# Adaptive-norm block with selective state-space scan and mixture of experts

A Trainium2 kernel in raw Bass, and a series of changes to it. Each change is traced through the code, then its result is given.

The kernel takes the tokens in 8 chunks of 512 and runs 10 software-pipelined steps; step `number` prepares chunk `number + 1`, scans chunk `number`, does the head of chunk `number - 1` and the 13 expert tiles of chunk `number - 2`. The tensor engine spreads state rows and router weights through a two-bank ring and runs the expert input matmuls through one `p3_bank` and one `p1_bank`. The vector engine runs the 16 scans per chunk and the products in `hidden` and `weigh`, the scalar engine makes decays and activations, GPSIMD multiplies and sums the states, and the sync engine moves data by DMA. Expert inputs pass from `p3_bank` to two `u3` slots, chosen by `j % 2`. Only counted semaphores order the engines, and `Chunk.count` turns a chunk and a position within it into the value to wait for.

## The inputs

The reference program's inputs, by name, type and shape:

~~~text
L0_attn_x: float32 [4, 1024, 128]
L0_attn_conv_w: float32 [128, 1, 4]
L0_attn_conv_b: float32 [128]
L0_attn_x_proj_dt_w: float32 [64, 128]
L0_attn_dt_proj_w: float32 [128, 64]
L0_attn_dt_proj_b: float32 [128]
L0_attn_B_proj_w: float32 [16, 128]
L0_attn_C_proj_w: float32 [16, 128]
L0_attn_A_log: float32 [128, 16]
L0_attn_D_param: float32 [128]
L0_ffn_gate_w: float32 [8, 128]
L0_ffn_gate_b: float32 [8]
L0_ffn_w1: float32 [8, 128, 176]
L0_ffn_b1: float32 [8, 176]
L0_ffn_w3: float32 [8, 128, 176]
L0_ffn_b3: float32 [8, 176]
L0_ffn_w2: float32 [8, 176, 128]
L0_ffn_b2: float32 [8, 128]
L0_ffn_sw1: float32 [128, 176]
L0_ffn_sb1: float32 [176]
L0_ffn_sw3: float32 [128, 176]
L0_ffn_sb3: float32 [176]
L0_ffn_sw2: float32 [176, 128]
L0_ffn_sb2: float32 [128]
L0_c: float32 [4, 128]
L0_wmod: float32 [128, 768]
~~~

## The kernel

This version passes the check below. Parts that the changes do not touch are left out, as marked.

~~~python
from contextlib import ExitStack
import concourse.bass as bass
from concourse import mybir
ALU = mybir.AluOpType
ACT = mybir.ActivationFunctionType
AX = mybir.AxisListType
F32 = mybir.dt.float32
BF16 = mybir.dt.bfloat16
U32 = mybir.dt.uint32
F32R = mybir.dt.float32r
HIGH_BITS = 0xFFFFF000
P = 128
CH = 512
SUB = CH // P
NB = 4
L = 1024
NCH = NB * L // CH
NS = 16
TAPS = 4
R = 64
E = 8
H = 176
HR = E * H
HA = HR + H
JR = HR // P
JA = -(-HA // P)
LAST = HA - (JA - 1) * P
EPS = 1e-5
HRING = 4
HP = 3
assert HR % P == 0
def width(j):
    return P if j < JA - 1 else LAST
class Chunk:
    def __init__(self, off, i=None, mult=0):
        self.off, self.i, self.mult = off, i, mult
        self.par = off % 2
    def plus(self, d):
        return Chunk(self.off + d, self.i, self.mult)
    def count(self, per, extra):
        v = self.off * per + extra
        return v if self.i is None else self.i * (self.mult * per) + v
EARLY = 8
SLOT_STATES = {1: 8, 3: 9, 5: 10, 7: 11, 9: 12, 10: 13, 11: 14, 12: 15}
assert EARLY + len(SLOT_STATES) == NS
DECAYS_0, DECAYS_1, DECAYS_2 = 4, 7, 14
AT_HT, AT_CONV, AT_SILU, AT_ENDS, AT_SPLIT, AT_SOFT, AT_MID = 3, 3, 7, 8, 9, 10, 11
ROUTER_STAGES = 14
STEPS = NCH + 2
def ring_order(number):
    scan, experts = number < NCH, number >= 2
    out = [("N", n) for n in range(EARLY)] if scan else []
    for slot in range(1, JA + 1):
        if experts and slot <= JR:
            out.append(("R", slot - 1))
        if scan and slot in SLOT_STATES:
            out.append(("N", SLOT_STATES[slot]))
    return out
def ring_start(number):
    return sum(len(ring_order(n)) for n in range(number))
def adaln_kernel(nc, x, conv_w, conv_b, xdt_w, dt_w, dt_b, b_w, c_w, a_log, d_par, gate_w, gate_b,
                 w1, b1, w3, b3, w2, b2, sw1, sb1, sw3, sb3, sw2, sb2, cond, wmod, out):
    x_tok = x.rearrange("b (k s p) d -> (b k) p s d", p=P, s=SUB)
    out_tok = out.rearrange("b (k s p) d -> (b k) p s d", p=P, s=SUB)
    c_dram = nc.dram_tensor("c_scratch", (2, NS, CH), F32).ap()
    with ExitStack() as ctx:
        def sb(name, shape, dt=F32):
            return ctx.enter_context(nc.sbuf_tensor(name, shape, dt))
        def bank(name, dt=F32):
            return ctx.enter_context(nc.psum_tensor(name, [P, CH], dt))
        def sem(name):
            return ctx.enter_context(nc.semaphore(name))
# ... lines 73 to 75 left out
        w3_lo = sb("w3_lo", [P, HA], F32R)
        w2_sb = sb("w2_sb", [P, JA, P])
        vec_rows = sb("vec_rows", [32, P])
        vec = sb("vec", [P, 32])
        B1, B3, CONVB, DPAR, DTB, SB2 = 0, JA, 2 * JA, 2 * JA + 1, 2 * JA + 2, 2 * JA + 3
        proj_rows = sb("proj_rows", [2 * NS + E, P])
        proj_t = sb("proj_t", [P, 2 * NS + E])
# ... lines 83 to 178 left out
        misc_t = misc[:, :].rearrange("p (s d) -> p s d", s=SUB)
        names = """w_in wr_in w2_in wm_in vz x_in ones_set id_set idb_set selz sel_s selp sel_e iota_set halo_set
        vecT vec_ready projT proj_ready bcw_ready cond_ready condT condt_ready dtT dtt_ready stepw_ps stepw_ready
        mod_ps mod_ready mod_a mod_b mods_ready aexp_ready aneg_ready b2_a b2_b b2_c b2_ready modp_set modm_set modt_set modg_set
        st1 mv1 ve1 r1 nt1 rstd1 xn1 xnT1 ht_ready halo conv_step conv_ready xc_ready zdt_ready zdt_abs zdt_used
        eneg_ready eone_ready lone_ready lzero_ready miss_ready dt_ready u_ready bcp_ready bhi_ready crow_ready
        brest_ready bmid_ready b_ready c_dram_in decay_ready
        bb_ready ub_done scan_done carry_done cmul acc_step acc_ready
        x_used x2_ready x2_done diag_set mods_b st2 mv2 ve2 r2 nt2 rstd2 xn2 xnT2 h2_ready hh_ready h2s_ready whi_ready wsplit_ready half_set base_ready lg_ready nmax_ready ls_ready
        ge_ready gsum_ready grec_ready score_ready biased_ready top_ready topi_ready topf_ready hot_ready hots_ready
        rw_ready rwh_ready rwr_ready rwm_ready r3_ready rwT_ready rwt_ready
        p3_ready u3_done p1_ready z_done s_done rwb_ready hg_done w2_done v2_ready out_ps out_ready
        st_out"""
        S = {n: sem(n) for n in names.split()}
        (w_in, wr_in, w2_in, wm_in, vz, x_in, ones_set, id_set, idb_set, selz, sel_s, selp, sel_e, iota_set,
         halo_set, vecT, vec_ready, projT, proj_ready, bcw_ready, cond_ready, condT, condt_ready, dtT, dtt_ready,
         stepw_ps, stepw_ready, mod_ps, mod_ready, mod_a, mod_b, mods_ready, aexp_ready, aneg_ready, b2_a, b2_b,
         b2_c, b2_ready, modp_set, modm_set, modt_set, modg_set, st1, mv1, ve1, r1, nt1, rstd1, xn1, xnT1, ht_ready, halo, conv_step,
         conv_ready, xc_ready, zdt_ready, zdt_abs, zdt_used, eneg_ready, eone_ready, lone_ready, lzero_ready, miss_ready,
         dt_ready, u_ready, bcp_ready, bhi_ready, crow_ready, brest_ready, bmid_ready, b_ready,
         c_dram_in, decay_ready, bb_ready, ub_done, scan_done, carry_done, cmul, acc_step, acc_ready,
         x_used, x2_ready, x2_done, diag_set, mods_b, st2, mv2, ve2, r2, nt2, rstd2, xn2, xnT2, h2_ready, hh_ready, h2s_ready, whi_ready, wsplit_ready, half_set, base_ready, lg_ready, nmax_ready,
         ls_ready, ge_ready, gsum_ready, grec_ready, score_ready, biased_ready, top_ready, topi_ready, topf_ready,
         hot_ready, hots_ready, rw_ready, rwh_ready, rwr_ready, rwm_ready, r3_ready, rwT_ready, rwt_ready,
         p3_ready, u3_done, p1_ready, z_done, s_done, rwb_ready, hg_done, w2_done, v2_ready, out_ps,
         out_ready, st_out) = S.values()
        c_in = [sem(f"c_in{g}") for g in range(4)]
        block = ctx.enter_context(nc.Block())
        def alone(eng):
            eng.nop(nofuse=True)
        def run(eng, step):
            step(0, Chunk(0))
            step(1, Chunk(1))
            with eng.Fori(0, (NCH - 4) // 2) as i:
                step(2, Chunk(2, i, 2))
                step(3, Chunk(3, i, 2))
            for number in range(NCH - 2, STEPS):
                step(number, Chunk(number))
        def stages(number):
            return number < NCH - 1, number < NCH, 1 <= number <= NCH, number >= 2
        @block.sync
        def _(sp):
            def rows(dst, src, s):
                sp.dma_start(dst, src).then_inc(s, 16)
            def one(v):
                return v.rearrange("(a n) -> a n", a=1)
# ... lines 225 to 227 left out
            rows(vec_rows[B1 + JR:B1 + JR + 1, :], one(sb1)[:, 0:P], wr_in)
            rows(vec_rows[B1 + JR + 1:B1 + JA, 0:LAST], one(sb1)[:, P:H], wr_in)
            rows(vec_rows[B3:B3 + JR, :], b3.rearrange("e h -> (e h)").rearrange("(k p) -> k p", p=P), wr_in)
            rows(vec_rows[B3 + JR:B3 + JR + 1, :], one(sb3)[:, 0:P], wr_in)
            rows(vec_rows[B3 + JR + 1:B3 + JA, 0:LAST], one(sb3)[:, P:H], wr_in)
            rows(vec_rows[CONVB:CONVB + 1, :], one(conv_b), wr_in)
            rows(vec_rows[DPAR:DPAR + 1, :], one(d_par), wr_in)
# ... lines 235 to 239 left out
            rows(w3_all[:, HR:HA], sw3, w_in)
            rows(w2_sb[:, 0:JR, :], w2.rearrange("e h d -> (e h) d").rearrange("(k p) d -> p k d", p=P), w2_in)
            rows(w2_sb[:, JR, :], sw2[0:P, :], w2_in)
            rows(w2_sb[0:LAST, JR + 1, :], sw2[P:H, :], w2_in)
            def load_x(k):
                if k.i is not None or k.off >= 2:
                    sp.wait_ge(x_used, k.plus(-2).count(1, 1))
                    alone(sp)
                num = k.off if k.i is None else k.i * k.mult + k.off
                sp.dma_start(x_sb[:, k.par, :, :], x_tok[num]).then_inc(x_in, 16)
            def save_c(k):
                sp.wait_ge(crow_ready, k.count(1, 1))
                sp.dma_start(c_dram[k.par], c_rows[NS:2 * NS, :]).then_inc(c_dram_in, 16)
                sp.wait_ge(c_dram_in, k.count(16, 16))
                alone(sp)
            def spread_c(k, g):
                if k.i is not None or k.off:
                    sp.wait_ge(cmul, k.count(NS, 4 * g + 4 - NS))
                src = c_dram[k.par, 4 * g:4 * g + 4, :].rearrange("(a n) t -> a n t", a=1)
                sp.dma_start(c_all[:, 4 * g:4 * g + 4, :], src.broadcast_to([P, 4, CH])).then_inc(c_in[g], 16)
# ... lines 260 to 270 left out
            def step(number, c):
                prep, scan, head, experts = stages(number)
                if prep:
                    load_x(c.plus(1))
                    save_c(c.plus(1))
                    for g in range(4):
                        spread_c(c.plus(1), g)
                if experts:
                    store(c.plus(-2))
            run(sp, step)
        @block.gpsimd
        def _(pool):
# ... lines 283 to 304 left out
            flat = sel_expert[:, :, :].rearrange("r j m -> r (j m)")
            pool.tensor_tensor(flat, sel_part[:, 0, :], sel_part[:, 1, :], ALU.add).then_inc(sel_e, 1)
            pool.wait_ge(sel_e, 1)
            pool.tensor_tensor(flat, flat, sel_part[:, 2, :], ALU.add).then_inc(sel_e, 1)
            pool.memset(half[:, :], -0.5).then_inc(half_set, 1)
            pool.iota(iota_f[:, :], [[1, E]], base=0, channel_multiplier=0,
                      allow_small_or_imprecise_dtypes=True).then_inc(iota_set, 1)
            def state(k, n):
                if n == 1 and (k.i is not None or k.off):
                    pool.wait_ge(acc_step, k.count(NS - 1, 0))
                pool.wait_ge(scan_done, k.count(NS, n + 1))
                if n % 4 == 0:
                    pool.wait_ge(c_in[n // 4], k.count(16, 16))
                h = h_s[:, n % HRING, :]
                if k.par == 0:
                    alone(pool)
                    pool.tensor_copy(carry[:, n:n + 1], h[:, CH - 1:CH]).then_inc(carry_done, 1)
                dst = acc[:, k.par, :] if n == 0 else hc[:, n % 2, :]
                if n >= 3:
                    pool.wait_ge(acc_step, k.count(NS - 1, n - 2))
                pool.tensor_tensor(dst, h, c_all[:, n, :], ALU.mult).then_inc(cmul, 1)
            def add(k, n):
                pool.wait_ge(cmul, k.count(NS, n + 1))
                if n >= 2:
                    pool.wait_ge(acc_step, k.count(NS - 1, n - 1))
                a = acc[:, k.par, :]
                pool.tensor_tensor(a, a, hc[:, n % 2, :], ALU.add).then_inc(acc_step, 1)
            def rsqrt_start(k, which, ve_sem, r_sem):
                pool.wait_ge(ve_sem, k.count(1, 1))
                pool.tensor_tensor(r0[:, which, :], ve[:, which, :], half[:, :], ALU.pow).then_inc(r_sem, 1)
            pool.wait_ge(half_set, 1)
            rsqrt_start(Chunk(0), 0, ve1, r1)
            def step(number, c):
                prep, scan, head, experts = stages(number)
                for n in range(NS):
                    if scan:
                        state(c, n)
                        if n >= 2:
                            add(c, n - 1)
                    if n == 1 and head:
                        rsqrt_start(c.plus(-1), 1, ve2, r2)
                    if n == 3 and prep:
# ... lines 347 to 351 left out
        def _(act):
# ... lines 353 to 368 left out
            def load_table(func):
                return act.activation(probe[:, :], some, func)
            def modulate_prep(k):
                act.wait_ge(xnT1, k.count(1, 1))
                act.wait_ge(modp_set, (k.off // 2 + 1) if k.i is None else k.i + k.off // 2 + 1)
                act.activation(h_t[:, k.par, TAPS - 1:], misc[:, :], ACT.Identity, bias=mod_prep[:, 0:1],
                               scale=mod_prep[:, 1:2]).then_inc(ht_ready, 1)
            def conv_silu(k):
                act.wait_ge(conv_ready, k.count(1, 1))
                act.activation(xc[:, k.par, :], cv[:, 1, :], ACT.Silu, bias=vec[:, CONVB:CONVB + 1])\
                   .then_inc(xc_ready, 1)
            def softplus_ends(k):
                bias = vec[:, DTB:DTB + 1]
                act.wait_ge(zdt_ready, k.count(1, 1))
                act.activation(z_abs[:, :], misc[:, :], ACT.Abs, bias=bias).then_inc(zdt_abs, 1)
                act.activation(z_pos[:, :], misc[:, :], ACT.Relu, bias=bias).then_inc(zdt_used, 1)
# ... lines 385 to 391 left out
            def split_high(k):
                act.wait_ge(bcp_ready, k.count(1, 1))
                act.activation(b_split[:, k.par, :], misc[0:96, :], ACT.Copy).then_inc(bhi_ready, 1)
                act.activation(c_rows[:, :], misc[0:32, :], ACT.Copy).then_inc(crow_ready, 1)
            def split_mid(k):
                act.wait_ge(brest_ready, k.count(1, 1))
                for lo, hi in ((32, 64), (64, 96)):
                    act.activation(b_split[lo:hi, k.par, :], b_rest[lo:hi, :], ACT.Copy).then_inc(bmid_ready, 1)
            def decays(k, first, end):
                if first == 0:
                    act.wait_ge(dt_ready, k.count(1, 1))
                    if k.i is None and k.off == 0:
                        act.wait_ge(mod_ps, 1)
                        act.wait_ge(sel_e, 2)
                for n in range(first, end):
                    if k.i is not None or k.off:
                        act.wait_ge(scan_done, k.count(NS, n + 1 - NS))
                    act.activation(decay[:, n, :], dt_sb[:, :], ACT.Exp, scale=a_neg[:, n:n + 1])\
                       .then_inc(decay_ready, 1)
            def u3_tile(k, j):
                m = width(j)
                act.wait_ge(p3_ready, k.count(JA, j + 1))
                if j >= 2:
                    act.wait_ge(z_done, k.count(JA, j - 1))
                act.activation(u3[0:m, j % 2, :], p3_bank[0:m, :], ACT.Identity, bias=vec[0:m, B3 + j:B3 + j + 1])\
                   .then_inc(u3_done, 1)
            def silu_tile(k, j):
                m = width(j)
                act.wait_ge(z_done, k.count(JA, j + 1))
                if j < JR:
                    dst = s_sb[0:m, j % 2, :]
                    if j >= 2:
                        act.wait_ge(hg_done, k.count(JR, j - 1))
                else:
                    dst = hg[0:m, j % HP, :]
                    act.wait_ge(w2_done, k.count(JA, j - HP + 1))
                act.activation(dst, z_sb[0:m, j % 2, :], ACT.Silu).then_inc(s_done, 1)
            act.wait_ge(aneg_ready, 1)
            some = vec[:, 0:1]
            act.wait_ge(vec_ready, 1)
            modulate_prep(Chunk(0))
            conv_silu(Chunk(0))
            softplus_ends(Chunk(0))
            split_high(Chunk(0))
            split_mid(Chunk(0))
            softplus(Chunk(0))
            def step(number, c):
                prep, scan, head, experts = stages(number)
                f, g, p = c.plus(-2), c.plus(-1), c.plus(1)
                if scan:
                    decays(c, DECAYS_0 if number else 0, DECAYS_1)
                if experts:
                    u3_tile(f, 0)
                if head:
                    act.wait_ge(x2_ready, g.count(1, 1))
                    act.wait_ge(st2, g.count(1, 1))
                    act.activation(x2[:, g.par, :], misc[:, :], ACT.Copy).then_inc(x2_done, 1)
                if experts:
                    u3_tile(f, 1)
                if scan:
                    decays(c, DECAYS_1, DECAYS_2)
                if head:
                    act.wait_ge(modm_set, (g.off // 2 + 1) if g.i is None else g.i + g.off // 2 + 1)
                    act.wait_ge(xnT2, g.count(1, 1))
                    act.activation(h2_t[:, :], misc[:, :], ACT.Identity, bias=mod_head[:, 0:1],
                                   scale=mod_head[:, 1:2]).then_inc(h2_ready, 1)
                if scan:
                    decays(c, DECAYS_2, NS)
                load_table(ACT.Silu)
                for slot in range(1, JA + 1):
                    if experts:
                        if 2 <= slot < JA:
                            u3_tile(f, slot)
                        silu_tile(f, slot - 1)
                    if prep:
                        if slot == AT_HT:
                            modulate_prep(p)
                        if slot == AT_SILU:
                            conv_silu(p)
                        if slot == AT_ENDS:
                            softplus_ends(p)
                        if slot == AT_SPLIT:
                            split_high(p)
                    if slot == AT_SOFT and head:
                        act.wait_ge(ls_ready, g.count(1, 1))
                        act.activation(ge[:, :, :], ls[:, :, :], ACT.Exp).then_inc(ge_ready, 1)
                    if slot == AT_SOFT and prep:
                        softplus(p)
                    if slot == AT_MID and prep:
                        split_mid(p)
                if number == 0:
                    load_table(ACT.Exp).then_inc(out_ready, 1)
                if experts:
                    act.wait_ge(w2_done, f.count(JA, JA))
                    act.activation(v2, y_bank[:, :], ACT.Identity, bias=mod_tail[:, 1:2],
                                   scale=mod_tail[:, 0:1]).then_inc(v2_ready, 1)
                if prep:
                    decays(p, 0, 2)
                if experts:
                    act.wait_ge(out_ps, f.count(1, 1))
                    if number >= NCH:
                        act.wait_ge(st_out, 16 * (number - 3))
                    act.activation(o_sb[:, f.par, :], misc[:, :], ACT.Copy).then_inc(out_ready, 1)
                if prep:
                    decays(p, 2, DECAYS_0)
                if head:
                    act.wait_ge(rwT_ready, g.count(1, 1))
                    act.activation(rw_t[:, g.par, :], y_bank[0:3 * E, :], ACT.Copy).then_inc(rwt_ready, 1)
            run(act, step)
        @block.tensor
        def _(pe):
            pe.wait_ge(id_set, 1)
            pe.wait_ge(wm_in, 16 * 13)
            pe.transpose(misc[:, 0:2 * NS + E], proj_rows[:, :], ident[0:2 * NS + E, 0:2 * NS + E])\
              .then_inc(projT, 1)
            pe.transpose(p3_bank[0:R, 0:P], dt_rows[:, :], ident[:, :]).then_inc(dtT, 1)
            pe.wait_ge(cond_ready, 1)
            pe.transpose(in_bank[0][:, 0:NB], cond_act[:, :], ident[0:NB, 0:NB]).then_inc(condT, 1)
            pe.wait_ge(wr_in, 16 * 10)
            pe.transpose(bc_bank[0][:, 0:32], vec_rows[:, :], ident[0:32, 0:32]).then_inc(vecT, 1)
# ... lines 512 to 523 left out
            def tok_to_feat(src):
                for s in range(SUB):
                    mm = pe.transpose(misc[:, s * P:(s + 1) * P], src[:, s, :], ident[:, :])
                return mm
            def add_transposed(src, diag, last):
                for s in range(SUB):
                    mm = pe.matmul(misc[:, s * P:(s + 1) * P], src[:, s * P:(s + 1) * P], diag,
                                   start=False, stop=last and s == SUB - 1)
                return mm
            def step_sizes(k):
                pe.wait_ge(xc_ready, k.count(1, 1))
                pe.wait_ge(ht_ready, k.count(1, 1))
                pe.matmul(misc[:, :], step_w[:, :], xc[:, k.par, :], start=True, stop=True).then_inc(zdt_ready, 1)
            def bc_proj(k):
                pe.wait_ge(zdt_used, k.count(1, 1))
                pe.wait_ge(zdt_abs, k.count(1, 1))
                pe.matmul(misc[0:96, :], bc_w[:, :, :].rearrange("p a n -> p (a n)"), xc[:, k.par, :],
                          start=True, stop=True).then_inc(bcp_ready, 1)
# ... lines 542 to 546 left out
            def first_states(k, number):
                order = ring_order(number) if number >= 0 else []
                pe.wait_ge(b_ready, k.count(1, 1))
                for n in range(2):
                    if order:
                        assert order[n - 2][0] == "N"
                        pe.wait_ge(ub_done, k.plus(-1).count(NS, order[n - 2][1] + 1))
                    pe.matmul(bc_bank[(ring_start(number + 1) + n) % 2][:, :], sel_state[:, n, :],
                              b_split[:, k.par, :], start=True, stop=True).then_inc(bb_ready, 1)
            first_states(Chunk(0), -1)
            def step(number, c):
                prep, scan, head, experts = stages(number)
                f, g, p = c.plus(-2), c.plus(-1), c.plus(1)
                order = ring_order(number)
                before = ring_order(number - 1) if number else []
                start = ring_start(number)
                def ring(kind, n):
                    q = order.index((kind, n))
                    back = 1 if q < 2 else 0
                    if number or not back:
                        kind0, n0 = before[q - 2] if back else order[q - 2]
                        if kind0 == "N":
                            pe.wait_ge(ub_done, c.plus(-back).count(NS, n0 + 1))
                        else:
                            pe.wait_ge(hg_done, f.plus(-back).count(JR, n0 + 1))
                    return bc_bank[(start + q) % 2]
                def state(n):
                    if not scan:
                        return
                    to = ring("N", n)
                    pe.matmul(to[:, :], sel_state[:, n, :], b_split[:, c.par, :], start=True, stop=True)\
                      .then_inc(bb_ready, 1)
                def weight(j):
                    pe.matmul(ring("R", j)[:, :], sel_expert[:, j, :], rw_t[:, f.par, :], start=True, stop=True)\
                      .then_inc(rwb_ready, 1)
                def experts_in(j):
                    m = width(j)
                    if j:
                        pe.wait_ge(u3_done, f.count(JA, j))
                    for hi, lo, to, done in ((w3_hi, w3_lo, p3_bank, p3_ready), (w1_hi, w1_lo, p1_bank, p1_ready)):
                        if j and done is p1_ready:
                            pe.wait_ge(z_done, f.count(JA, j))
                        cols = slice(j * P, j * P + m)
                        pe.matmul(to[0:m, :], hi[:, cols], h2_hi[:, f.par, :], start=True, stop=False)
                        pe.matmul(to[0:m, :], hi[:, cols], h2_lo[:, f.par, :], start=False, stop=False)
                        pe.matmul(to[0:m, :], lo[:, cols], h2_hi[:, f.par, :], start=False, stop=True)\
                          .then_inc(done, 1)
                def experts_out(j):
                    m = width(j)
                    if j < JR:
                        pe.wait_ge(hg_done, f.count(JR, j + 1))
                    else:
                        pe.wait_ge(s_done, f.count(JA, j + 1))
                    pe.matmul(y_bank[:, :], w2_sb[0:m, j, :], hg[0:m, j % HP, :], start=(j == 0),
                              stop=(j == JA - 1)).then_inc(w2_done, 1)
                if head:
                    pe.wait_ge(diag_set, (g.off // 2 + 1) if g.i is None else g.i + g.off // 2 + 1)
                    pe.wait_ge(out_ready, f.count(1, 1) if number > 1 else 1)
                    pe.matmul(misc[:, :], ident[:, :], x_sb[:, g.par, :, :].rearrange("p s d -> p (s d)"),
                              start=True, stop=False).then_inc(x_used, 1)
                    add_transposed(xc[:, g.par, :], gate_diag[:, 1, :], False)
                state(2)
                if experts:
                    if number == 2:
                        pe.wait_ge(wsplit_ready, 2)
                        pe.wait_ge(w2_in, 16 * 3)
                        pe.wait_ge(sel_e, 2)
                        pe.wait_ge(b2_ready, 1)
                    pe.wait_ge(h2s_ready, f.count(1, 1))
                    experts_in(0)
                state(3)
                if head:
                    pe.wait_ge(acc_step, g.count(NS - 1, NS - 1))
                    add_transposed(acc[:, g.par, :], gate_diag[:, 0, :], True).then_inc(x2_ready, 1)
                if experts:
                    experts_in(1)
                state(4)
                state(5)
                if head:
                    pe.wait_ge(xn2, g.count(1, 1))
                    pe.wait_ge(x2_done, g.count(1, 1))
                    tok_to_feat(xn[:, 1, :, :]).then_inc(xnT2, 1)
                for n in range(6, EARLY):
                    state(n)
                if head:
                    pe.wait_ge(h2_ready, g.count(1, 1))
                    for s in range(SUB):
                        mm = pe.matmul(misc[:, s * E:(s + 1) * E], h2_t[:, s * P:(s + 1) * P],
                                       proj_t[:, 2 * NS:2 * NS + E], start=True, stop=True)
                    mm.then_inc(lg_ready, 1)
                for slot in range(1, JA + 1):
                    if experts:
                        if 2 <= slot < JA:
                            experts_in(slot)
                        if slot <= JR:
                            if slot == 1:
                                pe.wait_ge(rwt_ready, f.count(1, 1))
                            weight(slot - 1)
                    if slot in SLOT_STATES:
                        state(SLOT_STATES[slot])
                    if experts:
                        if slot >= 2:
                            experts_out(slot - 2)
                        if slot == 3:
                            for q in range(3):
                                pe.matmul(y_bank[:, :], b2_part[:, q, :], rw_t[:, f.par, :], start=False, stop=False)
                    if prep:
                        if slot == AT_HT - 1:
                            pe.wait_ge(xn1, p.count(1, 1))
                            if head:
                                pe.wait_ge(ls_ready, g.count(1, 1))
                            else:
                                pe.wait_ge(brest_ready, p.count(1, 0))
                                pe.wait_ge(crow_ready, p.count(1, 0))
                            tok_to_feat(xn[:, 0, :, :]).then_inc(xnT1, 1)
                        if slot == AT_SILU:
                            step_sizes(p)
                        if slot == AT_ENDS:
                            bc_proj(p)
                if experts:
                    if prep:
                        pe.wait_ge(brest_ready, p.count(1, 1))
                        pe.wait_ge(crow_ready, p.count(1, 1))
                    elif not head:
                        pe.wait_ge(out_ready, f.count(1, 1))
                    pe.matmul(misc[:, :], ident[:, :], x2[:, f.par, :], start=True, stop=False)
                    experts_out(JA - 1)
                if prep:
                    first_states(p, number)
                if experts:
                    pe.wait_ge(v2_ready, f.count(1, 1))
                    add_transposed(v2, ident[:, :], True).then_inc(out_ps, 1)
                if head:
                    pe.wait_ge(r3_ready, g.count(1, 1))
                    for s in range(SUB):
                        mm = pe.matmul(y_bank[0:3 * E, s * P:(s + 1) * P],
                                       rw_part[:, s, :, :].rearrange("p a e -> p (a e)"), ident_b[:, :],
                                       start=True, stop=True)
                    mm.then_inc(rwT_ready, 1)
            run(pe, step)
        @block.vector
        def _(dve):
            dve.memset(vec_rows[:, :], 0.0).then_inc(vz, 1)
            dve.memset(h_t[:, 0, 0:TAPS - 1], 0.0).then_inc(halo_set, 1)
            dve.wait_ge(projT, 1)
            dve.tensor_copy(proj_t[:, :], misc[:, 0:2 * NS + E]).then_inc(proj_ready, 1)
            dve.wait_ge(dtT, 1)
            dve.tensor_copy(dt_t[:, :], p3_bank[0:R, 0:P]).then_inc(dtt_ready, 1)
            dve.wait_ge(condT, 1)
            dve.tensor_copy(cond_t[:, :], in_bank[0][:, 0:NB]).then_inc(condt_ready, 1)
            dve.wait_ge(vecT, 1)
# ... lines 698 to 738 left out
            dve.wait_ge(b2_c, 1)
            dve.tensor_tensor(b2_part[:, 2, :], b2_rest[:, :], b2_part[:, 1, :], ALU.subtract).then_inc(b2_ready, 1)
            dve.wait_ge(iota_set, 1)
            def moments(k, which, src, s_stats, s_mv, s_ve):
# ... lines 743 to 767 left out
            def prep_moments(k):
                dve.wait_ge(x_in, k.count(16, 16))
                moments(k, 0, x_sb[:, k.par, :, :], st1, mv1, ve1)
            def prep_normalise(k):
                normalise(k, 0, x_sb[:, k.par, :, :], r1, nt1, rstd1, xn1)
# ... lines 773 to 786 left out
            def step_miss(k):
                dve.wait_ge(eone_ready, k.count(1, 1))
                dve.scalar_tensor_tensor(miss, e_one, 1.0, e_neg[:, :], ALU.subtract, ALU.subtract)\
                   .then_inc(miss_ready, 1)
            def step_base(k):
                dve.wait_ge(miss_ready, k.count(1, 1))
                dve.tensor_tensor(z_pos[:, :], z_pos[:, :], miss, ALU.subtract).then_inc(base_ready, 1)
# ... lines 794 to 802 left out
            def scan_input(k):
                dve.wait_ge(dt_ready, k.count(1, 1))
                dve.tensor_tensor(u_sb[:, k.par, :], dt_sb[:, :], xc[:, k.par, :], ALU.mult).then_inc(u_ready, 1)
            def b_remainder(k):
                dve.wait_ge(bhi_ready, k.count(1, 1))
                dve.wait_ge(crow_ready, k.count(1, 1))
                dve.tensor_tensor(b_rest[:, :], misc[0:96, :], b_split[:, k.par, :], ALU.subtract)\
                   .then_inc(brest_ready, 1)
            def b_low(k):
                dve.wait_ge(bmid_ready, k.count(2, 2))
                low = b_split[64:96, k.par, :]
                dve.tensor_tensor(low, b_rest[64:96, :], low, ALU.subtract).then_inc(b_ready, 1)
# ... lines 815 to 824 left out
            def step(number, c):
                prep, scan, head, experts = stages(number)
                f, g, p = c.plus(-2), c.plus(-1), c.plus(1)
                order = ring_order(number)
                start = ring_start(number)
                def spread(kind, n):
                    return bc_bank[(start + order.index((kind, n))) % 2]
                def scan_state(n):
                    if not scan:
                        return
                    dve.wait_ge(ub_done, c.count(NS, n + 1))
                    dve.wait_ge(decay_ready, c.count(NS, n + 1))
                    if n >= HRING or number:
                        dve.wait_ge(cmul, c.count(NS, n - HRING + 1))
                    first = 0.0
                    if c.par == 1:
                        dve.wait_ge(carry_done, (c.off // 2 * NS + n + 1) if c.i is None
                                    else c.i * NS + (c.off // 2 * NS + n + 1))
                        first = carry[:, n:n + 1]
                    dve.tensor_tensor_scan(h_s[:, n % HRING, :], decay[:, n, :], in_bank[n % 2][:, :],
                                           first, ALU.mult, ALU.add).then_inc(scan_done, 1)
                def state_input(n):
                    if not scan:
                        return
                    if n == 0:
                        dve.wait_ge(u_ready, c.count(1, 1))
                    dve.wait_ge(bb_ready, c.count(NS, n + 1))
                    if n >= 2 or number:
                        dve.wait_ge(scan_done, c.count(NS, n - 1))
                    dve.tensor_tensor(in_bank[n % 2][:, :], u_sb[:, c.par, :], spread("N", n)[:, :], ALU.mult)\
                       .then_inc(ub_done, 1)
                def hidden(j):
                    if not experts:
                        return
                    m = width(j)
                    dve.wait_ge(u3_done, f.count(JA, j + 1))
                    dve.wait_ge(p1_ready, f.count(JA, j + 1))
                    if j >= 2:
                        dve.wait_ge(s_done, f.count(JA, j - 1))
                    dve.scalar_tensor_tensor(z_sb[0:m, j % 2, :], p1_bank[0:m, :],
                                             vec[0:m, B1 + j:B1 + j + 1], u3[0:m, j % 2, :],
                                             ALU.add, ALU.mult).then_inc(z_done, 1)
                def weigh(j):
                    if not experts:
                        return
                    dve.wait_ge(s_done, f.count(JA, j + 1))
                    dve.wait_ge(rwb_ready, f.count(JR, j + 1))
                    if j >= HP:
                        dve.wait_ge(w2_done, f.count(JA, j - HP + 1))
                    dve.tensor_tensor(hg[:, j % HP, :], s_sb[:, j % 2, :], spread("R", j)[:, :],
                                      ALU.mult).then_inc(hg_done, 1)
                def router(stage):
                    if not head or not 0 <= stage < ROUTER_STAGES:
                        return
                    if stage == 0:
# ... lines 880 to 929 left out
                        dve.tensor_tensor(rw_rest[:, :, :], rw[:, :, :], rw_part[:, :, 0, :], ALU.subtract)\
                           .then_inc(rwr_ready, 1)
                    elif stage == 12:
                        dve.wait_ge(rwr_ready, g.count(1, 1))
                        dve.tensor_copy(rw_part[:, :, 1, :], rw_rest[:, :, :]).then_inc(rwm_ready, 1)
                    else:
                        dve.wait_ge(rwm_ready, g.count(1, 1))
                        dve.tensor_tensor(rw_part[:, :, 2, :], rw_rest[:, :, :], rw_part[:, :, 1, :],
                                          ALU.subtract).then_inc(r3_ready, 1)
                if number % 2 == 1:
                    if head:
                        b = g.off // 2 if g.i is None else g.i + g.off // 2
                        dve.tensor_copy(mod_gate[:, :], mods[:, b, 2:4]).then_inc(modg_set, 1)
                        dve.wait_ge(modg_set, (g.off // 2 + 1) if g.i is None else g.i + g.off // 2 + 1)
                        dve.tensor_scalar(gate_diag[:, 0, :], ident[:, :], mod_gate[:, 0:1], None, ALU.mult)
                        dve.tensor_scalar(gate_diag[:, 1, :], ident[:, :], mod_gate[:, 1:2], None, ALU.mult)\
                           .then_inc(diag_set, 1)
                    if prep:
                        b = p.off // 2 if p.i is None else p.i + p.off // 2
                        dve.tensor_copy(mod_prep[:, :], mods[:, b, 0:2]).then_inc(modp_set, 1)
                state_input(0)
                state_input(1)
                scan_state(0)
                state_input(2)
                scan_state(1)
                hidden(0)
                state_input(3)
                scan_state(2)
                if head:
                    dve.wait_ge(x2_ready, g.count(1, 1))
                    moments(g, 1, misc_t, st2, mv2, ve2)
                    if number % 2 == 1:
                        b = g.off // 2 if g.i is None else g.i + g.off // 2
                        dve.tensor_copy(mod_head[:, :], mods[:, b, 4:6]).then_inc(modm_set, 1)
                    elif experts:
                        b = f.off // 2 if f.i is None else f.i + f.off // 2
                        dve.tensor_copy(mod_tail[:, :], mods[:, b, 6:8]).then_inc(modt_set, 1)
                state_input(4)
                scan_state(3)
                if head:
                    dve.wait_ge(x2_done, g.count(1, 1))
                    normalise(g, 1, x2[:, g.par, :].rearrange("p (s d) -> p s d", s=SUB), r2, nt2, rstd2, xn2)
                hidden(1)
                state_input(5)
                if prep:
                    prep_moments(p)
                scan_state(4)
                for n in range(6, EARLY):
                    state_input(n)
# ... lines 979 to 981 left out
                scan_state(EARLY - 1)
                if head:
                    dve.wait_ge(h2_ready, g.count(1, 1))
                    dve.tensor_scalar(h2_m.bitcast(U32), h2_t[:, :].bitcast(U32), HIGH_BITS, None,
# ... lines 986 to 991 left out
                    dve.tensor_tensor(h2_lo[:, g.par, :], h2_t[:, :], h2_m, ALU.subtract)\
                       .then_inc(h2s_ready, 1)
                    dve.wait_ge(nmax_ready, g.count(1, 1))
                    dve.tensor_tensor(ls[:, :, :], logits, nmax[:, :].unsqueeze(2).broadcast_to([P, SUB, E]),
                                      ALU.add).then_inc(ls_ready, 1)
                if number == 0:
# ... lines 998 to 1001 left out
                    for q, (hi, lo, part, whole) in enumerate(((w1_hi, w1_lo, w1_m, w1_all),
                                                               (w3_hi, w3_lo, w3_m, w3_all))):
                        dve.wait_ge(whi_ready, q + 1)
                        dve.tensor_copy(hi[:, :], part)
                        dve.tensor_tensor(lo[:, :], whole, part, ALU.subtract).then_inc(wsplit_ready, 1)
                pending = None
                for slot in range(1, JA + 1):
                    stage = 3 * (slot - AT_SOFT) - 1
                    if 2 <= slot < JA:
                        hidden(slot)
                    router(stage)
                    if pending is not None:
# ... lines 1014 to 1022 left out
                    if prep:
# ... lines 1024 to 1032 left out
                        if slot == AT_MID + 1:
                            b_low(p)
                for stage in range(3 * (JA + 1 - AT_SOFT) - 1, ROUTER_STAGES):
                    router(stage)
            run(dve, step)
_INS = ['L0_attn_x', 'L0_attn_conv_w', 'L0_attn_conv_b', 'L0_attn_x_proj_dt_w', 'L0_attn_dt_proj_w',
# ... lines 1039 to 1042 left out
_OUTS = [((4, 1024, 128), 'float32')]
def kernel(**inputs):
# ... lines 1045 to 1050 left out
    for name in _INS:
        a = _np.ascontiguousarray(inputs[name])
        arrays[f"in_{name}_dram"] = a
        args.append(nc.dram_tensor(f"in_{name}_dram", a.shape, _mybir.dt.from_np(a.dtype), kind="ExternalInput").ap())
    for i, (shape, dtype) in enumerate(_OUTS):
        dt = _mybir.dt.from_np(_np.dtype(dtype))
        args.append(nc.dram_tensor(f"out_{i}_dram", shape, dt, kind="ExternalOutput").ap())
# ... lines 1058 to 1062 left out
~~~

## The check

Each version is built for the chip and then run in the instruction-level simulator with its race detector on. The run must end, and the outputs must be finite and agree with the reference within bounds. A version can fail by a data race (a PSUM bank conflict among them), a semaphore race, a deadlock, NaN or inf, wrong values, a read of memory that it has not written, or a refusal by the build. The simulator fills memory that was never written with NaN and refuses most reads of bytes that still belong to an earlier tile.

## Change 1, to the kernel above

~~~diff
--- before.py
+++ after.py
@@ -43,7 +43,7 @@
 EARLY = 8
 SLOT_STATES = {1: 8, 3: 9, 5: 10, 7: 11, 9: 12, 10: 13, 11: 14, 12: 15}
 assert EARLY + len(SLOT_STATES) == NS
-DECAYS_0, DECAYS_1, DECAYS_2 = 4, 7, 14
+DECAYS_0, DECAYS_1, DECAYS_2 = 4, 9, 14
 AT_HT, AT_CONV, AT_SILU, AT_ENDS, AT_SPLIT, AT_SOFT, AT_MID = 3, 3, 7, 8, 9, 10, 11
 ROUTER_STAGES = 14
 STEPS = NCH + 2
@@ -446,8 +446,6 @@
                     act.wait_ge(x2_ready, g.count(1, 1))
                     act.wait_ge(st2, g.count(1, 1))
                     act.activation(x2[:, g.par, :], misc[:, :], ACT.Copy).then_inc(x2_done, 1)
-                if experts:
-                    u3_tile(f, 1)
                 if scan:
                     decays(c, DECAYS_1, DECAYS_2)
                 if head:
@@ -485,6 +483,8 @@
                     act.wait_ge(w2_done, f.count(JA, JA))
                     act.activation(v2, y_bank[:, :], ACT.Identity, bias=mod_tail[:, 1:2],
                                    scale=mod_tail[:, 0:1]).then_inc(v2_ready, 1)
+                if head:
+                    u3_tile(g, 0)
                 if prep:
                     decays(p, 0, 2)
                 if experts:
@@ -579,7 +579,7 @@
                 def weight(j):
                     pe.matmul(ring("R", j)[:, :], sel_expert[:, j, :], rw_t[:, f.par, :], start=True, stop=True)\
                       .then_inc(rwb_ready, 1)
-                def experts_in(j):
+                def experts_in(f, j):
                     m = width(j)
                     if j:
                         pe.wait_ge(u3_done, f.count(JA, j))
@@ -599,27 +599,19 @@
                         pe.wait_ge(s_done, f.count(JA, j + 1))
                     pe.matmul(y_bank[:, :], w2_sb[0:m, j, :], hg[0:m, j % HP, :], start=(j == 0),
                               stop=(j == JA - 1)).then_inc(w2_done, 1)
+                state(2)
                 if head:
                     pe.wait_ge(diag_set, (g.off // 2 + 1) if g.i is None else g.i + g.off // 2 + 1)
                     pe.wait_ge(out_ready, f.count(1, 1) if number > 1 else 1)
                     pe.matmul(misc[:, :], ident[:, :], x_sb[:, g.par, :, :].rearrange("p s d -> p (s d)"),
                               start=True, stop=False).then_inc(x_used, 1)
                     add_transposed(xc[:, g.par, :], gate_diag[:, 1, :], False)
-                state(2)
+                state(3)
                 if experts:
-                    if number == 2:
-                        pe.wait_ge(wsplit_ready, 2)
-                        pe.wait_ge(w2_in, 16 * 3)
-                        pe.wait_ge(sel_e, 2)
-                        pe.wait_ge(b2_ready, 1)
-                    pe.wait_ge(h2s_ready, f.count(1, 1))
-                    experts_in(0)
-                state(3)
+                    experts_in(f, 1)
                 if head:
                     pe.wait_ge(acc_step, g.count(NS - 1, NS - 1))
                     add_transposed(acc[:, g.par, :], gate_diag[:, 0, :], True).then_inc(x2_ready, 1)
-                if experts:
-                    experts_in(1)
                 state(4)
                 state(5)
                 if head:
@@ -637,7 +629,7 @@
                 for slot in range(1, JA + 1):
                     if experts:
                         if 2 <= slot < JA:
-                            experts_in(slot)
+                            experts_in(f, slot)
                         if slot <= JR:
                             if slot == 1:
                                 pe.wait_ge(rwt_ready, f.count(1, 1))
@@ -671,6 +663,17 @@
                         pe.wait_ge(out_ready, f.count(1, 1))
                     pe.matmul(misc[:, :], ident[:, :], x2[:, f.par, :], start=True, stop=False)
                     experts_out(JA - 1)
+                if head:
+                    if number == 1:
+                        pe.wait_ge(wsplit_ready, 2)
+                        pe.wait_ge(w2_in, 16 * 3)
+                        pe.wait_ge(sel_e, 2)
+                        pe.wait_ge(b2_ready, 1)
+                    pe.wait_ge(h2s_ready, g.count(1, 1))
+                    if number > 1:
+                        pe.wait_ge(u3_done, f.count(JA, JA))
+                        pe.wait_ge(z_done, f.count(JA, JA))
+                    experts_in(g, 0)
                 if prep:
                     first_states(p, number)
                 if experts:
@@ -950,9 +953,9 @@
                 state_input(0)
                 state_input(1)
                 scan_state(0)
+                hidden(0)
                 state_input(2)
                 scan_state(1)
-                hidden(0)
                 state_input(3)
                 scan_state(2)
                 if head:
~~~

The change issues `experts_in(g, 0)` at the end of the preceding step, moves `hidden(0)` earlier, sets `DECAYS_1` to 9, removes `u3_tile(f, 1)` and adds `u3_tile(g, 0)` after the `v2` activation. Two things are to be checked: whether `experts_in(g, 0)` writes `p1_bank` only after its last reader has finished, and whether each `p3_bank` tile is copied to `u3` exactly once before `u3_done` releases the bank.

When `number > 1`, `experts_in(g, 0)` stands behind `pe.wait_ge(z_done, f.count(JA, JA))`. `hidden(12)`, the last reader of `p1_bank` for chunk f, raises `z_done` to that count. In step 1 no expert tile has used the bank. This place holds.

In step 1 `u3_tile(g, 0)` copies tile 0 of chunk 0 into `u3` slot 0 and lifts `u3_done` to 1. In step 2 the remaining early call is still `u3_tile(f, 0)`, with f chunk 0: tile 0 is copied twice, tile 1 never. `hidden(0)` needs `u3_done` 1 and `p1_ready` 1, both raised in step 1, so it may read slot 0 right after `scan_state(0)`. The second copy waits for `p3_ready` 1 only, because the `z_done` wait begins at `j >= 2`, and the decays ahead of it wait for scans of the previous chunk. Nothing places its write after that read.

The second copy's increment also lets `hidden(1)` read slot 1, which no `u3_tile` filled. That fault comes later, since it needs the racing copy's own increment.

Verdict: it fails with a data race.

Result: the version failed with a data race.

~~~text
RaceCondition: Single-core race (core 0)
WRITE(mix_work) without proper synchronization with prior op READ(mix_work) which is DVE instruction #234, but this WRITE is only synchronized with DVE instructions through #230.
Prior Instruction I-4367 : DVE TensorScalarPtr wait:S[p1_ready]>=R[DVE_tmp_4363] out=[dt.float32@mix_work_set+3584:[[7168, 128], [1, 512]]] in=[dt.float32@p1_bank_set:[[512, 128], [1, 512]], dt.float32@vec_set:[[32, 128], [1, 1]], dt.float32@mix_work_set+2560:[[7168, 128], [1, 512]]] op0=AluOpType.add reverse0=False op1=AluOpType.mult reverse1=False apply_transpose=False is_tensor_scalar_addr=False is_scalar_tensor_tensor=True is_tensor_tensor_scan=False negate_second_output=False  update:S[z_done]++1
[cut]
~~~

## Change 2, to the kernel above

~~~diff
--- before.py
+++ after.py
@@ -43,7 +43,7 @@
 EARLY = 8
 SLOT_STATES = {1: 8, 3: 9, 5: 10, 7: 11, 9: 12, 10: 13, 11: 14, 12: 15}
 assert EARLY + len(SLOT_STATES) == NS
-DECAYS_0, DECAYS_1, DECAYS_2 = 4, 7, 14
+DECAYS_0, DECAYS_1, DECAYS_2 = 4, 9, 14
 AT_HT, AT_CONV, AT_SILU, AT_ENDS, AT_SPLIT, AT_SOFT, AT_MID = 3, 3, 7, 8, 9, 10, 11
 ROUTER_STAGES = 14
 STEPS = NCH + 2
@@ -441,7 +441,7 @@
                 if scan:
                     decays(c, DECAYS_0 if number else 0, DECAYS_1)
                 if experts:
-                    u3_tile(f, 0)
+                    u3_tile(f, 1)
                 if head:
                     act.wait_ge(x2_ready, g.count(1, 1))
                     act.wait_ge(st2, g.count(1, 1))
@@ -485,6 +485,8 @@
                     act.wait_ge(w2_done, f.count(JA, JA))
                     act.activation(v2, y_bank[:, :], ACT.Identity, bias=mod_tail[:, 1:2],
                                    scale=mod_tail[:, 0:1]).then_inc(v2_ready, 1)
+                if head:
+                    u3_tile(g, 0)
                 if prep:
                     decays(p, 0, 2)
                 if experts:
@@ -579,7 +581,7 @@
                 def weight(j):
                     pe.matmul(ring("R", j)[:, :], sel_expert[:, j, :], rw_t[:, f.par, :], start=True, stop=True)\
                       .then_inc(rwb_ready, 1)
-                def experts_in(j):
+                def experts_in(f, j):
                     m = width(j)
                     if j:
                         pe.wait_ge(u3_done, f.count(JA, j))
@@ -599,27 +601,19 @@
                         pe.wait_ge(s_done, f.count(JA, j + 1))
                     pe.matmul(y_bank[:, :], w2_sb[0:m, j, :], hg[0:m, j % HP, :], start=(j == 0),
                               stop=(j == JA - 1)).then_inc(w2_done, 1)
+                state(2)
                 if head:
                     pe.wait_ge(diag_set, (g.off // 2 + 1) if g.i is None else g.i + g.off // 2 + 1)
                     pe.wait_ge(out_ready, f.count(1, 1) if number > 1 else 1)
                     pe.matmul(misc[:, :], ident[:, :], x_sb[:, g.par, :, :].rearrange("p s d -> p (s d)"),
                               start=True, stop=False).then_inc(x_used, 1)
                     add_transposed(xc[:, g.par, :], gate_diag[:, 1, :], False)
-                state(2)
+                state(3)
                 if experts:
-                    if number == 2:
-                        pe.wait_ge(wsplit_ready, 2)
-                        pe.wait_ge(w2_in, 16 * 3)
-                        pe.wait_ge(sel_e, 2)
-                        pe.wait_ge(b2_ready, 1)
-                    pe.wait_ge(h2s_ready, f.count(1, 1))
-                    experts_in(0)
-                state(3)
+                    experts_in(f, 1)
                 if head:
                     pe.wait_ge(acc_step, g.count(NS - 1, NS - 1))
                     add_transposed(acc[:, g.par, :], gate_diag[:, 0, :], True).then_inc(x2_ready, 1)
-                if experts:
-                    experts_in(1)
                 state(4)
                 state(5)
                 if head:
@@ -637,7 +631,7 @@
                 for slot in range(1, JA + 1):
                     if experts:
                         if 2 <= slot < JA:
-                            experts_in(slot)
+                            experts_in(f, slot)
                         if slot <= JR:
                             if slot == 1:
                                 pe.wait_ge(rwt_ready, f.count(1, 1))
@@ -671,6 +665,17 @@
                         pe.wait_ge(out_ready, f.count(1, 1))
                     pe.matmul(misc[:, :], ident[:, :], x2[:, f.par, :], start=True, stop=False)
                     experts_out(JA - 1)
+                if head:
+                    if number == 1:
+                        pe.wait_ge(wsplit_ready, 2)
+                        pe.wait_ge(w2_in, 16 * 3)
+                        pe.wait_ge(sel_e, 2)
+                        pe.wait_ge(b2_ready, 1)
+                    pe.wait_ge(h2s_ready, g.count(1, 1))
+                    if number > 1:
+                        pe.wait_ge(u3_done, f.count(JA, JA))
+                        pe.wait_ge(z_done, f.count(JA, JA))
+                    experts_in(g, 0)
                 if prep:
                     first_states(p, number)
                 if experts:
@@ -950,9 +955,9 @@
                 state_input(0)
                 state_input(1)
                 scan_state(0)
+                hidden(0)
                 state_input(2)
                 scan_state(1)
-                hidden(0)
                 state_input(3)
                 scan_state(2)
                 if head:
~~~

The change issues `experts_in(g, 0)` one step earlier, adds `u3_tile(g, 0)` after the `v2` activation, replaces the first `u3_tile(f, 0)` by `u3_tile(f, 1)`, moves `hidden(0)` and sets `DECAYS_1` to 9. Two things are to be checked: whether `u3_done` rises exactly `JA` times per chunk, and whether the `z_done` count that `experts_in(f, 1)` awaits can be reached from `hidden(0)`.

For one chunk `u3_done` rises once in `u3_tile(g, 0)`, once in the call before the `x2` copy, once in the `u3_tile(f, 1)` kept after it, and 11 times in slots 2 to 12: 14 against `JA` = 13. Both calls with tile 1 write `u3` slot 1. Apart from the second call's own wait for the same `p3_ready` count, the only waits between them are those on `x2_ready` and `st2`. `x2_ready` follows `experts_in(f, 1)`, which asks for `u3_done` at tile 0's count; `st2` follows `scan_state(2)`, which asks for a decay of the preceding step. Neither rests on the first copy, so the second write to the slot is unordered: a data race.

`hidden(0)` needs tile 0's `u3_done` and `p1_ready`, both issued a step earlier, and stands right behind `scan_state(0)`; the awaited `z_done` can be reached.

In step 2 both copies hold tile 1's values, so that pair alone leaves the right bytes on a chip. The surplus count does harm: `experts_in(f, 3)` may overwrite `p3_bank` before `u3_tile(f, 2)` reads it. That lies in the slots, after the race.

Verdict: it fails with a data race.

Result: the version failed with a data race.

~~~text
RaceCondition: Single-core race (core 0)
WRITE(mix_work) without proper synchronization with prior op WRITE(mix_work) which is Activation instruction #98, but this WRITE is only synchronized with Activation instructions through #90.
Prior Instruction I-1300 : ACT Activation wait:S[p3_ready]>=R[Activation_tmp_1297] out=[dt.float32@mix_work_set+3072:[[7168, 128], [1, 512]]] in=[dt.float32@p3_bank_set:[[512, 128], [1, 512]], dt.float32@vec_set+14:[[32, 128], [1, 1]], 1, 0] func=ActivationFunctionType.Identity  update:S[u3_done]++1
Current Instruction I-1309 : ACT Activation wait:S[p3_ready]>=R[Activation_tmp_1297] out=[dt.float32@mix_work_set+3072:[[7168, 128], [1, 512]]] in=[dt.float32@p3_bank_set:[[512, 128], [1, 512]], dt.float32@vec_set+14:[[32, 128], [1, 1]], 1, 0] func=ActivationFunctionType.Identity  update:S[u3_done]++1
~~~

## Change 3, to the kernel above

~~~diff
--- before.py
+++ after.py
@@ -43,7 +43,7 @@
 EARLY = 8
 SLOT_STATES = {1: 8, 3: 9, 5: 10, 7: 11, 9: 12, 10: 13, 11: 14, 12: 15}
 assert EARLY + len(SLOT_STATES) == NS
-DECAYS_0, DECAYS_1, DECAYS_2 = 4, 7, 14
+DECAYS_0, DECAYS_1, DECAYS_2 = 4, 9, 14
 AT_HT, AT_CONV, AT_SILU, AT_ENDS, AT_SPLIT, AT_SOFT, AT_MID = 3, 3, 7, 8, 9, 10, 11
 ROUTER_STAGES = 14
 STEPS = NCH + 2
@@ -441,13 +441,11 @@
                 if scan:
                     decays(c, DECAYS_0 if number else 0, DECAYS_1)
                 if experts:
-                    u3_tile(f, 0)
+                    u3_tile(f, 1)
                 if head:
                     act.wait_ge(x2_ready, g.count(1, 1))
                     act.wait_ge(st2, g.count(1, 1))
                     act.activation(x2[:, g.par, :], misc[:, :], ACT.Copy).then_inc(x2_done, 1)
-                if experts:
-                    u3_tile(f, 1)
                 if scan:
                     decays(c, DECAYS_1, DECAYS_2)
                 if head:
@@ -485,6 +483,8 @@
                     act.wait_ge(w2_done, f.count(JA, JA))
                     act.activation(v2, y_bank[:, :], ACT.Identity, bias=mod_tail[:, 1:2],
                                    scale=mod_tail[:, 0:1]).then_inc(v2_ready, 1)
+                if head:
+                    u3_tile(g, 0)
                 if prep:
                     decays(p, 0, 2)
                 if experts:
@@ -579,7 +579,7 @@
                 def weight(j):
                     pe.matmul(ring("R", j)[:, :], sel_expert[:, j, :], rw_t[:, f.par, :], start=True, stop=True)\
                       .then_inc(rwb_ready, 1)
-                def experts_in(j):
+                def experts_in(f, j):
                     m = width(j)
                     if j:
                         pe.wait_ge(u3_done, f.count(JA, j))
@@ -599,27 +599,19 @@
                         pe.wait_ge(s_done, f.count(JA, j + 1))
                     pe.matmul(y_bank[:, :], w2_sb[0:m, j, :], hg[0:m, j % HP, :], start=(j == 0),
                               stop=(j == JA - 1)).then_inc(w2_done, 1)
+                state(2)
                 if head:
                     pe.wait_ge(diag_set, (g.off // 2 + 1) if g.i is None else g.i + g.off // 2 + 1)
                     pe.wait_ge(out_ready, f.count(1, 1) if number > 1 else 1)
                     pe.matmul(misc[:, :], ident[:, :], x_sb[:, g.par, :, :].rearrange("p s d -> p (s d)"),
                               start=True, stop=False).then_inc(x_used, 1)
                     add_transposed(xc[:, g.par, :], gate_diag[:, 1, :], False)
-                state(2)
+                state(3)
                 if experts:
-                    if number == 2:
-                        pe.wait_ge(wsplit_ready, 2)
-                        pe.wait_ge(w2_in, 16 * 3)
-                        pe.wait_ge(sel_e, 2)
-                        pe.wait_ge(b2_ready, 1)
-                    pe.wait_ge(h2s_ready, f.count(1, 1))
-                    experts_in(0)
-                state(3)
+                    experts_in(f, 1)
                 if head:
                     pe.wait_ge(acc_step, g.count(NS - 1, NS - 1))
                     add_transposed(acc[:, g.par, :], gate_diag[:, 0, :], True).then_inc(x2_ready, 1)
-                if experts:
-                    experts_in(1)
                 state(4)
                 state(5)
                 if head:
@@ -637,7 +629,7 @@
                 for slot in range(1, JA + 1):
                     if experts:
                         if 2 <= slot < JA:
-                            experts_in(slot)
+                            experts_in(f, slot)
                         if slot <= JR:
                             if slot == 1:
                                 pe.wait_ge(rwt_ready, f.count(1, 1))
@@ -671,6 +663,17 @@
                         pe.wait_ge(out_ready, f.count(1, 1))
                     pe.matmul(misc[:, :], ident[:, :], x2[:, f.par, :], start=True, stop=False)
                     experts_out(JA - 1)
+                if head:
+                    if number == 1:
+                        pe.wait_ge(wsplit_ready, 2)
+                        pe.wait_ge(w2_in, 16 * 3)
+                        pe.wait_ge(sel_e, 2)
+                        pe.wait_ge(b2_ready, 1)
+                    pe.wait_ge(h2s_ready, g.count(1, 1))
+                    if number > 1:
+                        pe.wait_ge(u3_done, f.count(JA, JA))
+                        pe.wait_ge(z_done, f.count(JA, JA))
+                    experts_in(g, 0)
                 if prep:
                     first_states(p, number)
                 if experts:
@@ -950,9 +953,9 @@
                 state_input(0)
                 state_input(1)
                 scan_state(0)
+                hidden(0)
                 state_input(2)
                 scan_state(1)
-                hidden(0)
                 state_input(3)
                 scan_state(2)
                 if head:
~~~

The change moves expert tile 0 into the preceding step on the tensor and scalar engines, leaves one `u3_tile(f, 1)` before the `x2` copy, moves `hidden(0)` ahead of `state_input(2)` and sets `DECAYS_1` to 9. Two things are to be checked: whether `u3_tile(g, 0)` overwrites its `u3` slot only after `hidden(JA - 1)` has read it, and whether the wait on `h2s_ready` before `experts_in(g, 0)` can always be met.

`hidden(12)` reads `u3` slot 0, as 12 % 2 = 0, and raises `z_done` to `f.count(JA, JA)`. `u3_tile(g, 0)` writes that slot with no `z_done` wait of its own. It waits for `p3_ready` from `experts_in(g, 0)`, which the tensor engine reaches, when `number > 1`, only past `pe.wait_ge(z_done, f.count(JA, JA))`. `silu_tile(f, 12)` earlier in the scalar queue awaits the same count. Step 1 has no earlier chunk. The write follows the read.

`h2s_ready` rises with the `h2_lo` subtraction, behind `h2_ready`. The vector engine's subtraction, the scalar engine's `h2_t` and the `xnT2` transposes all precede their slot loops, while `experts_in(g, 0)` follows its own. Ahead of them `experts_in(f, 1)` needs `u3_done` from the preceding step's `u3_tile(g, 0)` and `z_done` from `hidden(0)`. `hidden(0)` needs tile 0 and follows `scan_state(0)`, whose decay comes from `decays(p, 0, 2)` a step earlier. None of these waits for `experts_in(g, 0)`, so the wait is met. Copies per chunk are 1 + 1 + 11 = 13.

Verdict: it passes the check.

Result: the version passed the check.

## Change 4, on top of change 3

~~~diff
--- before.py
+++ after.py
@@ -43,7 +43,7 @@
 EARLY = 8
 SLOT_STATES = {1: 8, 3: 9, 5: 10, 7: 11, 9: 12, 10: 13, 11: 14, 12: 15}
 assert EARLY + len(SLOT_STATES) == NS
-DECAYS_0, DECAYS_1, DECAYS_2 = 4, 9, 14
+DECAYS_0, DECAYS_1, DECAYS_2 = 4, 7, 14
 AT_HT, AT_CONV, AT_SILU, AT_ENDS, AT_SPLIT, AT_SOFT, AT_MID = 3, 3, 7, 8, 9, 10, 11
 ROUTER_STAGES = 14
 STEPS = NCH + 2
~~~

The change sets `DECAYS_1` from 9 to 7, so the decays of states 7 and 8 are issued after `u3_tile(f, 1)` and the `x2` copy instead of before them. Two things are to be checked: whether the `x2_ready` and `st2` waits can be met before those two decays are issued, and whether `decay_ready` still counts the states in the order in which `scan_state` consumes them.

`x2_ready` comes from the tensor engine after `state(2)`, `state(3)`, `experts_in(f, 1)` and the wait for chunk g's `acc_step`. The two states need `ub_done` of states 0 and 1. `experts_in(f, 1)` needs tile 0's `u3_done`, raised in the preceding step, and its `z_done` from `hidden(0)`, which follows `scan_state(0)`. Chunk g's sums use decays issued in earlier steps. `st2` comes from `moments(g, 1, ...)`, placed after `scan_state(2)`. So of chunk c only decays 0 to 2 are needed here; decays 0 to 3 were issued in the preceding step and 4 to 6 stand ahead of the wait. States 7 and 8 are not needed, and both waits can be met.

Each decay adds 1 to `decay_ready`. From chunk 1 on the calls cover 0–1, 2–3, 4–6, 7–13 and 14–15, and 2 + 2 + 3 + 7 + 2 = 16. Chunk 0 has 0–6, 7–13 and 14–15, again 16. The states ascend without gap, so `c.count(NS, n + 1)` in `scan_state(n)` stands for decay n.

Verdict: it passes the check.

Result: the version passed the check.
